# A change to a kernel

A Trainium2 kernel in raw Bass. Each change is traced through the code before it is run; then its result is given, and at the end why.

## The inputs

From the reference program:

~~~python
kernel_name = 'mk_hybrid_d1_jaxref_r8_a47c65'
~~~

The reference program's inputs, by name, type and shape:

~~~text
L0_attn_a_hidden_states: float32 [2, 512, 256]
L0_attn_a_w_qkv: float32 [768, 256]
L0_attn_a_b_qkv: float32 [768]
L0_attn_a_w_out: float32 [256, 256]
L0_attn_a_b_out: float32 [256]
L0_attn_b_q_kernel: float32 [16, 256, 128]
L0_attn_b_kv_kernel: float32 [2, 8, 256, 128]
L0_attn_b_out_kernel: float32 [16, 128, 256]
L0_attn_b_q_norm_scale: float32 [128]
L0_attn_b_k_norm_scale: float32 [128]
L0_ffn_wg_router: float32 [32, 256]
L0_ffn_w_gate: float32 [32, 256, 176]
L0_ffn_w_up: float32 [32, 256, 176]
L0_ffn_w_down: float32 [32, 176, 256]
L0_ffn_ws_gate: float32 [256, 352]
L0_ffn_ws_up: float32 [256, 352]
L0_ffn_ws_down: float32 [352, 256]
~~~

## The kernel

This version passes the check below. Parts that the changes do not touch are left out, as marked.

~~~python
from contextlib import ExitStack
import concourse.bass as bass
import numpy as np
from concourse import mybir
ALU = mybir.AluOpType
ACT = mybir.ActivationFunctionType
F32 = mybir.dt.float32
F32R = mybir.dt.float32r
BF16 = mybir.dt.bfloat16
I32 = mybir.dt.int32
U16 = mybir.dt.uint16
U32 = mybir.dt.uint32
X = mybir.AxisListType.X
P = 128
D = 256
DC = D // P
TOK = 1024
TILES = TOK // P
# ... lines 19 to 21 left out
E = 32
TOP_K = 6
F_EXP = 176
F_SH = 352
CAP = 2 * (TOK * TOP_K // E)
SLOTS = E * CAP
ST = 2
MAIN = ST * P
assert CAP == MAIN + P
MOST_FULL = min(E, (TOK * TOP_K) // (MAIN + 1))
ROW = 320
ID = D + E
SPARE = ST * P
# ... lines 35 to 45 stand in the diff
LOGITS, PICKS, GATES, PLACES = range(1, 5)
FULL = 1 + BATCHES * PLACES
NOWHERE = 1.0e6
# ... lines 49 to 51 left out
HD = 128
WINDOW = 128
assert WINDOW == P
# ... lines 55 to 81 left out
def program(nc, x_in, w_qkv_a, b_qkv_a, w_out_a, b_out_a, w_qkv_b, w_out_b, q_scale, k_scale, w_router,
            w_shared, w_gate_up, w_down, identity_in, before_in, rope_in, mask_in, slot_rows, expert_out, out):
    with ExitStack() as ctx:
# ... lines 85 to 98 left out
        raw = sb("raw", [P, 2, DC * GU + 2 * D])
        identity = sb("identity", [P, P])
        before = sb("before", [P, 2, P], BF16)
# ... lines 102 to 121 left out
        over = sb("over", [P, OVER])
        def part(start, *shape):
# ... lines 124 to 169 left out
        gate_sb, h_sb = gate_h[:, 0], gate_h[:, 1]
        weights_in = [raw[:, 1], raw[:, 0], third_raw]
# ... lines 172 to 185 left out
        bank = [ctx.enter_context(nc.psum_tensor(f"bank{k}", [P, 512], F32)) for k in range(8)]
# ... lines 187 to 221 left out
        def rsqrt_step(k, steps, value, eps, scale, n, work):
            v, y, t = (work[:, m, 0:n] for m in (2, 0, 1))
            steps.wait()
            if k == 0:
                op = nc.vector.tensor_scalar(v, value, scale, eps, ALU.mult, ALU.add)
# ... lines 227 to 229 left out
            elif k == 2:
                op = nc.vector.tensor_scalar(y.bitcast(I32), t.bitcast(I32), -1.0, RSQRT_MAGIC,
                                             ALU.mult, ALU.add)
            elif k % 3 == 0:
                op = nc.vector.scalar_tensor_tensor(t, v, -0.5, y, ALU.mult, ALU.mult)
            elif k % 3 == 1:
                op = nc.vector.tensor_tensor(t, t, y, ALU.mult)
            else:
                op = nc.vector.scalar_tensor_tensor(y, t, 1.5, y, ALU.add, ALU.mult)
            steps.did(op)
        def normalising(steps, first, ready, place=BT):
            tiles = [x_tok[:, bass.ds(first + i, 1), :].rearrange("p o d -> p (o d)") for i in range(BT)]
# ... lines 242 to 250 left out
            for i in range(BT):
                yield nc.vector.tensor_scalar(xn[:, place + i, 0:D], tiles[i], mean_var[:, i, 0:1],
                                              row_rstd[:, 0, i:i + 1], ALU.subtract, ALU.mult).then_inc(ready, 1)
# ... lines 254 to 264 left out
        def matmul3(out, hi, lo, rhs_hi, rhs_lo, start, stop):
            nc.tensor.matmul(out, hi, rhs_lo, start=start, stop=False)
            nc.tensor.matmul(out, lo, rhs_hi, start=False, stop=False)
            return nc.tensor.matmul(out, hi, rhs_hi, start=False, stop=stop)
# ... lines 269 to 275 left out
        def places(n, start, *shape):
            size = int(np.prod(shape))
            return [halves[:, k, start:start + n * size].rearrange("p (k n) -> p k n", k=n) for k in range(2)], \
                start + n * size
        (wf_hi, wf_lo), at = places(2, 0, SW)
        (h_hi, h_lo), at = places(2, at, SEQ)
# ... lines 282 to 287 stand in the diff
                    sp.wait_ge(s["whi"], j - 1)
                    sp.wait_ge(s["wlo"], j - 1)
                sp.dma_start(raw[:, j % 2, 0:SW], w_shared[j]).then_inc((s["raw0"], s["raw1"])[j % 2], 16)
        rows_of = token_rows.rearrange("(e r) d -> e r d", r=CAP)
        def expert_traffic(sp, layer, sums):
# ... lines 293 to 295 left out
            dns = (s["dn0"], s["dn1"], s["dn2"])
            row_view = rows_of[:, 0:MAIN, :].rearrange("e (p m) d -> e p (m d)", m=ST)
            def gate_up(e):
                if e >= RING:
                    sp.wait_ge(s["ewlo"], e - RING + 1)
                elif e < 2:
                    sp.wait_ge(s["wlo"], e + 2)
                sp.dma_start(weights_in[e % RING][:, 0:DC * GU], w_gate_up[e]).then_inc(gus[e % RING], 16)
            def down(e):
                if e >= RING:
                    sp.wait_ge(s["dn_mm"], e - RING + 1)
# ... lines 307 to 314 stand in the diff
                    sp.wait_ge(s["taken"], e - 1)
                sp.dma_start(rows_in[:, e % 2].rearrange("p m d -> p (m d)"), row_view[e]).then_inc(ins[e % 2], 16)
            for e in range(2):
# ... lines 318 to 340 left out
        def sums_back(sp, layer, sums):
            sp.wait_ge(all_added, layer + 1)
            for b in range(BATCHES):
                tiles = slice(BT * b, BT * (b + 1))
                for t, of in ((x_tok, sums[0]), (odd_sums, sums[1])):
                    sp.dma_start(t[:, tiles, :], of[b * SEQ:(b + 1) * SEQ, :].rearrange("(i p) d -> p i d", p=P)) \
# ... lines 347 to 396 left out
        def attention_a_pe(pe):
            pe.wait_ge(x_loaded, 32)
            with pe.Fori(0, BATCHES) as b:
                pe.wait_ge(a["xn"], BT * b + BT)
                transpose_batch(a["xnT"])
                pe.wait_ge(a["whi"], 1)
# ... lines 403 to 453 left out
        def ffn_pe(pe, s, first_xn):
# ... lines 455 to 491 left out
            def up(j, h):
                u = 2 * j + h
                tok = slice(h * SEQ, (h + 1) * SEQ)
                if h == 0:
                    pe.wait_ge(s["whi"], j + 1)
# ... lines 497 to 501 left out
                for c in range(DC):
                    w = slice(c * P, (c + 1) * P)
# ... lines 504 to 508 left out
                for c in range(DC):
                    w = slice(D + c * P, D + (c + 1) * P)
# ... lines 511 to 513 left out
            def down(j, h):
# ... lines 515 to 517 left out
                for m in range(DC):
                    w = slice(2 * D + m * P, 2 * D + (m + 1) * P)
# ... lines 520 to 522 left out
            up(0, 0)
            count_earlier(1)
            for u in range(1, 2 * SHT):
                up(u // 2, u % 2)
# ... lines 527 to 538 left out
            def turn_rows(e):
# ... lines 540 to 544 left out
                for c in range(DC):
                    for m in range(ST):
                        last = nc.tensor.transpose(bank[e % 2][:, c * MAIN + m * P:c * MAIN + (m + 1) * P],
                                                   rows_in[:, e % 2, m, c * P:(c + 1) * P], identity[:, :])
                last.then_inc(s["t_mm"], 1)
# ... lines 550 to 558 stand in the diff
                pe.wait_ge(s["whi"], e + SHT + 1)
                pe.wait_ge(s["ewlo"], e + 1)
                pe.wait_ge(s["thi"], e + 1)
# ... lines 562 to 574 stand in the diff
                if e >= 2:
                    pe.wait_ge(s["copied"], ST * (e - 1))
# ... lines 577 to 585 stand in the diff
            turn_rows(1)
            for e in range(E):
                gate_up(e)
                if e + 2 < E:
                    turn_rows(e + 2)
# ... lines 591 to 597 stand in the diff
                                               rows_in[:, 0, 0, c * P:(c + 1) * P], identity[:, :])
                last.then_inc(s["t_mm"], 1)
            turn_more(0)
            down_rows(E - 1)
            count = pe.value_load(full_count[0:1, 0:1], min_val=1, max_val=MOST_FULL)
            with pe.Fori(0, count) as j:
                pe.wait_ge(s["whi"], j + (E + SHT + 1))
# ... lines 605 to 620 stand in the diff
            pe.wait_ge(bb["whi"], 2 * DC)
            pe.wait_ge(bb["wlo"], 2 * DC)
            pe.wait_ge(wb_loaded, 32)
# ... lines 624 to 628 left out
            def project(t, c):
# ... lines 630 to 640 left out
                for k in range(DC):
                    x = slice((t % BT) * P, (t % BT + 1) * P)
# ... lines 643 to 708 left out
            for t in range(TILES):
                more = t + 1 < TILES
# ... lines 711 to 738 left out
        def attention_a_act(act):
            act.wait_ge(wa_loaded, 32)
            nc.scalar.activation(wa_hi, w_raw_a, ACT.Copy).then_inc(a["whi"], 1)
            act.wait_ge(const_loaded, 64)
            nc.scalar.activation(wr_hi[:, :, :], w_raw_router, ACT.Copy).then_inc(a["whi"], 1)
            with act.Fori(0, BATCHES) as b:
                for c in range(DC):
                    act.wait_ge(a["xnT"], DC * b + c + 1)
                    nc.scalar.activation(xT_hi[:, c, 0:SEQ], bank[c][:, :], ACT.Copy).then_inc(a["xhi"], 1)
# ... lines 748 to 757 left out
                def copy_probs(q):
                    act.wait_ge(a["pt_mm"], BT * b + q + 1)
                    nc.scalar.activation(pT_a[:, :, q * P:(q + 1) * P], split(bank[2 + q % 2][:, :], BT),
                                         ACT.Copy).then_inc(a["pt"], 1)
# ... lines 762 to 770 left out
        def ffn_act(act, layer):
            s = f[layer]
            def split_tokens(hb):
                for c in range(DC):
                    act.wait_ge(s["xnT"], DC * hb + c + 1)
                    nc.scalar.activation(xT_hi[:, c, hb * SEQ:(hb + 1) * SEQ], bank[2 * hb + c][:, :], ACT.Copy) \
                        .then_inc(s["xhi"], 1)
                act.wait_ge(s["route_mm"], 3 * hb + 1)
                nc.scalar.activation(hid[:, hb, :], bank[6 + hb][:, :], ACT.Copy).then_inc(s["logitT"], 1)
            def shared_weights(j):
# ... lines 781 to 783 left out
                nc.scalar.activation(wf_hi[:, j % 2, :], raw[:, j % 2, 0:SW], ACT.Copy).then_inc(s["whi"], 1)
            def exponentials(hb):
                act.wait_ge(s["routed"], LOGITS + PLACES * hb)
                tiles = slice(BT * hb, BT * hb + BT)
# ... lines 788 to 794 left out
            for u in range(2 * SHT):
# ... lines 796 to 803 left out
                nc.scalar.activation(h_hi[:, h, :], hid[:, h, :], ACT.Copy).then_inc(s["hhi"], 1)
                if h == 0 and 1 <= j < SHT - 1:
                    shared_weights(j + 1)
            for h in range(2):
                act.wait_ge(s["d_mm"], s.earlier["d_mm"] + 2 * (SHT - 1) + h + 1)
                nc.scalar.activation(yT[:, 0, h * SEQ:(h + 1) * SEQ], bank[2 * h][:, :], ACT.Copy) \
                    .then_inc(s["y0"], 1)
            def split_gate_up(e):
# ... lines 812 to 819 stand in the diff
                    act.wait_ge(s["eu_mm"], e - 1)
                nc.scalar.activation(xe_hi[:, e % 2, :], bank[e % 2][:, :], ACT.Copy).then_inc(s["thi"], 1)
            def silu(e):
# ... lines 823 to 827 left out
                nc.scalar.activation(gate_sb[:, e % 2, :], bank[2 + e % 2][:, :], ACT.Silu).then_inc(s["gate"], 1)
            def copy_result(e):
                par = e % 2
                act.wait_ge(s["dn_mm"], e + 1)
                act.wait_ge(s["taken"], e + 1)
                if e >= 2:
                    act.wait_ge((s["out0"], s["out1"])[par], 16 * ST * (e // 2))
                for m in range(ST):
                    nc.scalar.activation(rows_out[:, par, m, :], bank[6 + par][:, m * D:(m + 1) * D], ACT.Copy,
# ... lines 837 to 845 left out
                if e + 2 < E:
                    split_gate_up(e + 2)
                    split_rows(e + 2)
# ... lines 849 to 857 stand in the diff
                nc.scalar.activation(both[:, :, 0:P], split(bank[0][:, :], DC)[:, :, 0:P], ACT.Copy) \
# ... lines 859 to 865 stand in the diff
            more_rows(0)
            more_down(0)
            copy_result(E - 1)
            count = act.value_load(full_count[0:1, 0:1], min_val=1, max_val=MOST_FULL)
            with act.Fori(0, count) as j:
# ... lines 871 to 886 stand in the diff
            nc.scalar.activation(pause[:, :], expert_ids[:, 0:1], ACT.Copy)
        def attention_b_act(act):
            act.wait_ge(wb_loaded, 32)
            w_raw = split(w_raw_b, DC)
            for c in range(DC):
                nc.scalar.activation(halves[:, 0, c * WB:(c + 1) * WB], w_raw[:, c, 0:WB], ACT.Copy) \
                    .then_inc(bb["whi"], 1)
                nc.scalar.activation(wb(0, c, CHUNKS - 1), w_raw[:, c, WB:QKV_B], ACT.Copy).then_inc(bb["whi"], 1)
            KQ = K_CHUNKS + Q_CHUNKS
            def round_rows(b):
                for c in range(DC):
                    act.wait_ge(bb["xnT"], DC * b + c + 1)
                    nc.scalar.activation(xT_hi[:, c, 0:SEQ], bank[c][:, :], ACT.Copy).then_inc(bb["xhi"], 1)
            def square(t, c):
                act.wait_ge(bb["proj"], CHUNKS * t + c + 1)
                src = bank[c % 2][:, :]
                if c < KQ:
# ... lines 904 to 906 left out
                    for h in range(CH):
                        of = slice(h * HD, (h + 1) * HD)
                        last = nc.scalar.activation(squares[:, c % 2, of], src[:, of], ACT.Square,
                                                    accum_out=ss[:, t % 2, c * CH + h:c * CH + h + 1])
                    last.then_inc(bb["sq"], 1)
                else:
                    k = (c - KQ) * CH * HD
                    nc.scalar.activation(v_b[:, t % 3, k:k + CH * HD], src, ACT.Copy).then_inc(bb["v"], 1)
            def copy_transposed(t, m):
# ... lines 916 to 921 left out
                nc.scalar.activation(dst, split(bank[2][:, :], CH), ACT.Copy).then_inc(bb["t"], 1)
            def exponentials(t, g):
                n = NKV * t + g
                keys = slice(0 if t % BT else P, 2 * P)
# ... lines 926 to 934 left out
            def copy_probs(t, g):
# ... lines 936 to 939 left out
                k = slice(0 if t % BT else 1, 2)
                nc.scalar.activation(pT_b[:, n % 2, k, :], split(bank[3][:, :], 2)[:, k, :],
                                     ACT.Copy).then_inc(bb["pt"], 1)
            def copy_encoded(t, g):
# ... lines 944 to 946 left out
                nc.scalar.activation(encT[:, 2 * g:2 * g + 2, :], split(bank[7][:, 0:D], 2),
                                     ACT.Copy).then_inc(bb["e"], 1)
# ... lines 949 to 954 left out
            for t in range(TILES):
                more = t + 1 < TILES
# ... lines 957 to 981 left out
        def attention_a_dve(dve):
            dve.wait_ge(x_loaded, 32)
            normalise(Steps(dve, a["step"]), 0, a["xn"])
            dve.wait_ge(a["whi"], 1)
            nc.vector.tensor_tensor(wa_lo, w_raw_a, wa_hi.bitcast(F32), ALU.subtract).then_inc(a["wlo"], 1)
            dve.wait_ge(const_loaded, 64)
            dve.wait_ge(a["whi"], 2)
            nc.vector.tensor_tensor(wr_lo[:, :, :], w_raw_router, wr_hi[:, :, :].bitcast(F32), ALU.subtract) \
                .then_inc(a["wlo"], 1)
            with dve.Fori(0, BATCHES) as b:
                steps = Steps(dve, a["step"], b * STEPS_A + STEPS_LN)
                for c in range(DC):
                    dve.wait_ge(a["xhi"], DC * b + c + 1)
                    nc.vector.tensor_tensor(xT_lo[:, c, 0:SEQ], bank[c][:, :], xT_hi[:, c, 0:SEQ].bitcast(F32),
                                            ALU.subtract).then_inc(a["xlo"], 1)
# ... lines 997 to 1028 left out
        def ffn_dve(dve, layer, x_ready, x_count, between=None):
            s = f[layer]
            steps = Steps(dve, s["step"])
            def split_tokens(hb):
                for c in range(DC):
                    dve.wait_ge(s["xhi"], DC * hb + c + 1)
                    tok = slice(hb * SEQ, (hb + 1) * SEQ)
                    nc.vector.tensor_tensor(xT_lo[:, c, tok], bank[2 * hb + c][:, :],
                                            xT_hi[:, c, tok].bitcast(F32), ALU.subtract).then_inc(s["xlo"], 1)
            def shared_weights(j):
                dve.wait_ge(s["whi"], j + 1)
                nc.vector.tensor_tensor(wf_lo[:, j % 2, :], raw[:, j % 2, 0:SW],
                                        wf_hi[:, j % 2, :].bitcast(F32), ALU.subtract).then_inc(s["wlo"], 1)
            def less_maximum(hb):
                of = slice(BT * hb, BT * hb + BT)
# ... lines 1044 to 1049 left out
            def routing(hb):
                tiles = range(BT * hb, BT * hb + BT)
                of = slice(BT * hb, BT * hb + BT)
# ... lines 1053 to 1089 left out
                nc.vector.tensor_tensor(xn[:, place:place + BT, D:ID], route[:, 2, of], spread(small[:, 2, of], E),
                                        ALU.mult).then_inc(s["routed"], 1)
# ... lines 1092 to 1127 left out
            for m in range(ST + 1):
                steps.did(nc.vector.tensor_scalar(unfilled[:, :, m], fill, slot_of[:, m:m + 1], spare[:, m:m + 1],
                                                  ALU.is_le, ALU.mult))
            steps.did(nc.vector.tensor_scalar(fuller[:, 1, :], expert_ids[:, :], -1.0, float(E), ALU.mult,
# ... lines 1132 to 1134 left out
            steps.did(nc.vector.tensor_tensor(fuller[:, 1, :], fuller[:, 0, :], fuller[:, 1, :], ALU.mult))
            for r in range(ROUNDS):
# ... lines 1137 to 1139 left out
                if r < ROUNDS - 1:
                    steps.wait()
                    steps.did(nc.vector.scalar_tensor_tensor(fuller[:, 1, :], fuller[:, 1, :], best[:, 7:8],
                                                             fuller[:, 1, :], ALU.is_lt, ALU.mult))
# ... lines 1144 to 1146 left out
            steps.did(nc.vector.tensor_scalar(full_ids[:, :], full_top[:, :], -1.0, float(E), ALU.mult,
# ... lines 1148 to 1152 left out
            for u in range(2 * SHT):
# ... lines 1154 to 1158 left out
                nc.vector.tensor_tensor(hid[:, h, :], gated[:, h, :], bank[5][:, :], ALU.mult) \
# ... lines 1160 to 1163 left out
                nc.vector.tensor_tensor(h_lo[:, h, :], hid[:, h, :], h_hi[:, h, :].bitcast(F32),
                                        ALU.subtract).then_inc(s["hlo"], 1)
# ... lines 1166 to 1175 left out
            def split_rows(e):
                if e >= 2:
                    dve.wait_ge(s["eu_mm"], e - 1)
                dve.wait_ge(s["thi"], e + 1)
                nc.vector.tensor_tensor(xe_lo[:, e % 2, :], bank[e % 2][:, :], xe_hi[:, e % 2, :].bitcast(F32),
                                        ALU.subtract).then_inc(s["tlo"], 1)
            def take(e):
                par = e % 2
                dve.wait_ge((s["in0"], s["in1"])[par], 16 * (e // 2) + 16)
                nc.vector.tensor_copy(gates[:, e, :], rows_in[:, par, :, D + e])
                nc.vector.tensor_tensor(row_ids[:, e, :], rows_in[:, par, :, ID], unfilled[:, e, 0:ST],
                                        ALU.max).then_inc(s["taken"], 1)
            def hidden(e):
                par = e % 2
                dve.wait_ge(s["gate"], e + 1)
                dve.wait_ge(s["eu_mm"], e + 1)
                if e >= 2:
# ... lines 1193 to 1208 stand in the diff
                split_rows(e)
                take(e)
            for e in range(E):
                hidden(e)
                if e + 2 < E:
                    split_gate_up(e + 2)
                    split_rows(e + 2)
                    take(e + 2)
# ... lines 1217 to 1231 stand in the diff
                nc.vector.tensor_copy(gates[:, E, 0:1], rows_in[:, 0, 0, bass.ds(D + e, 1)])
                nc.vector.tensor_tensor(third_id[:, :], rows_in[:, 0, 0, ID:ID + 1],
                                        unfilled[:, bass.ds(e, 1), ST], ALU.max).then_inc(s["taken"], 1)
            dve.wait_ge(s["ewlo"], E)
            more_gate_up(0)
            more_rows(0)
            take_more(0, first=True)
            count = dve.value_load(full_count[0:1, 0:1], min_val=1, max_val=MOST_FULL)
# ... lines 1240 to 1248 stand in the diff
            for c in range(DC if between else 0):
                between(c)
            for b in range(BATCHES):
                add_sums(dve, layer, b)
        def split_weights_b(c):
            w_raw = split(w_raw_b, DC)
            nc.vector.wait_ge(bb["whi"], 2 * c + 2)
            part_hi = halves[:, 0, c * WB:(c + 1) * WB]
            nc.vector.tensor_tensor(halves[:, 1, c * WB:(c + 1) * WB], w_raw[:, c, 0:WB],
                                    part_hi.bitcast(F32), ALU.subtract).then_inc(bb["wlo"], 1)
            nc.vector.tensor_tensor(wb(1, c, CHUNKS - 1), w_raw[:, c, WB:QKV_B],
                                    wb(0, c, CHUNKS - 1).bitcast(F32), ALU.subtract).then_inc(bb["wlo"], 1)
        def attention_b_dve(dve):
# ... lines 1262 to 1266 left out
            def rest_of_rows(b):
                for c in range(DC):
                    dve.wait_ge(bb["xhi"], DC * b + c + 1)
                    nc.vector.tensor_tensor(xT_lo[:, c, 0:SEQ], bank[c][:, :], xT_hi[:, c, 0:SEQ].bitcast(F32),
                                            ALU.subtract).then_inc(bb["xlo"], 1)
# ... lines 1272 to 1275 left out
            def rotate(t, c, newton):
# ... lines 1277 to 1283 left out
                nc.vector.tensor_tensor(rope_a[:, c % 2], heads, cos, ALU.mult)
                newton()
                for half in range(2):
                    to = slice(half * HD // 2, (half + 1) * HD // 2)
                    of = slice((1 - half) * HD // 2, (2 - half) * HD // 2)
                    sin = tables[:, tab + 1, t % BT, to].unsqueeze(1).to_broadcast([P, CH, HD // 2])
                    last = nc.vector.tensor_tensor(rope_b[:, c % 2, :, to], heads[:, :, of], sin, ALU.mult)
# ... lines 1291 to 1293 left out
            def maximum(t, g, newton):
                n = NKV * t + g
                first = 0 if t % BT else P
                keys = slice(first, 2 * P)
                dve.wait_ge(bb["s_mm"], n + 1)
                nc.vector.memset(turn[:, :], 0.0)
                for h in range(2):
                    of = slice(2 * P * h + first, 2 * P * (h + 1))
                    steps.did(nc.vector.tensor_tensor_reduce(
                        out=s_b[:, n % 2, h, keys], in0=bank[5 + n % 2][:, of],
# ... lines 1304 to 1307 left out
                nc.vector.scalar_tensor_tensor(nb[:, n % 4, :], mx[:, n % 4, :], -1.0,
                                               rqs[:, t % 2, 2 * g:2 * g + 2], ALU.mult, ALU.mult) \
# ... lines 1310 to 1359 left out
            for t in range(TILES):
                more = t + 1 < TILES
# ... lines 1362 to 1390 left out
            assert steps.n == STEPS_B, steps.n
# ... lines 1392 to 1399 left out
        def make_tables(pool):
            pool.wait_ge(rope_loaded, 16 * 7)
            pool.wait_ge(f[0]["hlo"], 2 * SHT)
            for k in range(4):
                nc.gpsimd.tensor_tensor(tables[:, k], rope_raw[:, k % 2],
                                        scales_raw[:, k, :].unsqueeze(1).to_broadcast([P, BT, HD]), ALU.mult) \
                    .then_inc(bb["tab"], 1)
        def ffn_pool(pool, layer, sums, between=None):
            s = f[layer]
            pool.wait_ge(s["routed"], 1)
            nc.gpsimd.memset(third_raw[:, DC * GU + D:], 0.0).then_inc(s["zeroed"], 1)
            for i in range(TILES):
                if i % BT == 0:
                    pool.wait_ge(s["routed"], PLACES * (i // BT + 1))
                for k in range(TOP_K):
                    nc.gpsimd.indirect_dma_start(
                        out=token_rows, out_offset=bass.IndirectOffsetOnAxis(ap=slot_ids[:, i, k:k + 1], axis=0),
# ... lines 1417 to 1420 left out
            def add_rows(e):
                k, par = e // 2, e % 2
                outs = (s["out0"], s["out1"])[par]
# ... lines 1424 to 1426 left out
                for m in range(ST):
                    nc.gpsimd.indirect_dma_start(
                        out=sums[par], out_offset=bass.IndirectOffsetOnAxis(ap=row_ids[:, e, m:m + 1], axis=0),
                        in_=rows_out[:, par, m, :], in_offset=None, bounds_check=TOK + SPARE - 1,
                        compute_op=ALU.add).then_inc(outs, 16)
            pool.wait_ge(x_stored, 16 * (layer + 1))
            nc.gpsimd.memset(h_sb[:, :, MAIN:2 * MAIN], 0.0).then_inc(s["zeroed"], 1)
            def load_more(j, first=False):
                e = pool.value_load(full_ids[0:1, bass.ds(j, 1)], min_val=0, max_val=E - 1)
                if first:
                    pool.wait_ge(s["ewlo"], E - 2)
# ... lines 1438 to 1440 left out
                else:
                    pool.wait_ge(s["ewlo"], j + E)
# ... lines 1443 to 1446 left out
                nc.gpsimd.tensor_tensor(pool_turn[:, :], expert_ids[:, 0:1], expert_ids[:, 0:1], ALU.add) \
                    .then_inc(s["ids"], 1)
                landed = weights_in[(E - 3) % RING]
# ... lines 1450 to 1459 stand in the diff
            for e in range(E - 2):
                add_rows(e)
            load_more(0, first=True)
            for e in range(E - 2, E):
                add_rows(e)
            count = pool.value_load(full_count[0:1, 0:1], min_val=1, max_val=MOST_FULL)
            with pool.Fori(0, count) as j:
# ... lines 1467 to 1472 left out
                nc.gpsimd.tensor_tensor(pool_turn[:, :], expert_ids[:, 0:1], expert_ids[:, 0:1], ALU.add) \
                    .then_inc(s["ids"], 1)
                nc.gpsimd.indirect_dma_start(
# ... lines 1476 to 1482 stand in the diff
            nc.gpsimd.tensor_tensor(pool_turn[:, :], expert_ids[:, 0:1], expert_ids[:, 0:1],
                                    ALU.add).then_inc(all_added, 1)
        @block.gpsimd
        def _(pool):
# ... lines 1487 to 1490 left out
            for t, pattern, base, by in (
                    (slot_of[:, 0:ST], [[1, ST]], 0, ST), (slot_of[:, ST:ST + 1], [[1, 1]], MAIN, 1),
# ... lines 1493 to 1498 left out
            with pool.Fori(0, BATCHES) as b:
                pool.wait_ge(a["xn"], BT * b + BT)
                xt = x_tok[:, bass.ds(BT * b, BT), :]
# ... lines 1502 to 1506 left out
            for t in range(TILES):
                for c in range(KQ):
# ... lines 1509 to 1517 left out
                    if c == K_CHUNKS:
                        pool.wait_ge(bb["rk"], t + 1)
                        pool.wait_ge(bb["rot"], n)
                        for k in range(K_CHUNKS):
                            scale = rk[:, t % 2, k * CH:(k + 1) * CH].rearrange("p (i h) -> p i h", i=2)
                            nc.gpsimd.tensor_tensor(roped[k], roped[k],
                                                    scale.unsqueeze(3).to_broadcast([P, 2, CH // 2, HD]),
                                                    ALU.mult).then_inc(bb["krot"], 1)
            ffn_pool(pool, 1, sums_1)
def constants():
    one = np.uint16(0x3F80)
    identity = np.eye(P, dtype=np.float32)
    before = np.stack([np.triu(np.full((P, P), one), 1), np.full((P, P), one)], 1)
    frac = np.arange(0, HD, 2, dtype=np.float32) / HD
    angle = np.arange(SEQ, dtype=np.float32)[:, None] / np.float32(10000.0) ** frac
    cos, sin = np.cos(angle), np.sin(angle)
    rope = np.stack([np.concatenate([cos, cos], 1), np.concatenate([-sin, sin], 1)])
    rope = np.ascontiguousarray(rope.reshape(2, BT, P, HD).transpose(2, 0, 1, 3)).astype(np.float32)
    q, s = np.arange(P)[:, None], np.arange(P)[None, :]
    mask = np.stack([np.where(s > q, 0, MASKED), np.where(s <= q, 0, MASKED)], 1).astype(np.float32)
    return identity, before, rope, mask
def kernel(L0_attn_a_hidden_states, L0_attn_a_w_qkv, L0_attn_a_b_qkv, L0_attn_a_w_out, L0_attn_a_b_out,
           L0_attn_b_q_kernel, L0_attn_b_kv_kernel, L0_attn_b_out_kernel, L0_attn_b_q_norm_scale,
           L0_attn_b_k_norm_scale, L0_ffn_wg_router, L0_ffn_w_gate, L0_ffn_w_up, L0_ffn_w_down,
# ... lines 1542 to 1544 left out
    def arr(t):
        return np.asarray(t)
    x = arr(L0_attn_a_hidden_states)
    kv = arr(L0_attn_b_kv_kernel)
    w_qkv_b = np.concatenate([kv[0], arr(L0_attn_b_q_kernel), kv[1]])
    w_qkv_b = w_qkv_b.transpose(1, 0, 2).reshape(DC, P, QKV_B).transpose(1, 0, 2)
    pad = SHT * P - F_SH
    def hidden_tiles(w):
        w = np.pad(arr(w), ((0, 0), (0, pad)))
# ... lines 1554 to 1564 stand in the diff
        "w_qkv_a": arr(L0_attn_a_w_qkv).T,
        "b_qkv_a": arr(L0_attn_a_b_qkv).reshape(6, P).T,
        "w_out_a": arr(L0_attn_a_w_out).T,
        "b_out_a": arr(L0_attn_a_b_out),
        "w_qkv_b": w_qkv_b,
        "w_out_b": arr(L0_attn_b_out_kernel),
        "q_scale": arr(L0_attn_b_q_norm_scale),
        "k_scale": arr(L0_attn_b_k_norm_scale),
# ... lines 1573 to 1579 stand in the diff
        "mask": mask,
    }
    arrays = {f"in_{n}": np.ascontiguousarray(v) for n, v in arrays.items()}
# ... lines 1583 to 1590 left out
    return r.results[0]["out_x"].reshape(x.shape)
~~~

## The check

Each version is built for the chip and then run in the instruction-level simulator with its race detector on. The run must end, and the outputs must be finite and agree with the reference within bounds. A version can fail by a data race, a semaphore race, a deadlock, NaN or inf, wrong values, a read of memory that it has not written, or a refusal by the build. The simulator fills memory that was never written with NaN and refuses most reads of bytes that still belong to an earlier tile.

## Change 1, to the kernel above

~~~diff
--- before.py
+++ after.py
@@ -35,11 +35,11 @@
 ZERO = 3072
 CLEARED = 16 * (SLOTS * ROW // P // ZERO + 2 * 3)
 ROUNDS = (MOST_FULL + 7) // 8
-F_TAIL = F_EXP - P
-TAIL_UP = 64
-assert 0 < F_TAIL <= TAIL_UP - 16 and P == TAIL_UP + F_TAIL + 16
-TAIL = TAIL_UP + F_TAIL
-GU = 3 * P
+F_HALF = F_EXP // 2
+GU = 2 * F_EXP
+F_TAIL = P // 2
+F_MAIN = F_EXP - F_TAIL
+assert F_HALF < F_MAIN <= P and F_TAIL < F_MAIN
 RING = 3
 SHT = (F_SH + P - 1) // P
 SW = 3 * D
@@ -282,6 +282,20 @@
         (we_hi, we_lo), at = places(2, at, DC * GU)
         (xe_hi, xe_lo), at = places(2, at, DC * MAIN)
         assert at <= DC * WB
+        def stationary(weights, c, part):
+            if part < 2:
+                return weights[:, (2 * c + part) * F_MAIN:(2 * c + part + 1) * F_MAIN]
+            return weights[:, 2 * DC * F_MAIN + c * P:2 * DC * F_MAIN + (c + 1) * P]
+        def natural(weights):
+            by_half = weights[:, 0:DC * GU].rearrange("p (c k n) -> p c k n", c=DC, k=2)
+            return by_half[:, :, :, 0:F_MAIN], by_half[:, :, :, F_MAIN:F_EXP]
+        def sorted_parts(weights):
+            return [t.rearrange("p (c k n) -> p c k n", c=DC, k=2)
+                    for t in (weights[:, 0:2 * DC * F_MAIN], weights[:, 2 * DC * F_MAIN:DC * GU])]
+        def down_pieces(w, of):
+            more = F_MAIN - F_HALF
+            return ((w[0:F_HALF, 0:D], of[:, 0:D]), (w[F_HALF:F_MAIN, 0:D], of[0:more, D:2 * D]),
+                    (w[0:F_TAIL, D:2 * D], of[more:F_HALF, D:2 * D]))
         def shared_loads(sp, s, first=0, end=SHT):
             for j in range(first, end):
                 if j >= 2:
@@ -307,8 +321,8 @@
                 elif e == RING - 1:
                     sp.wait_ge(s["zeroed"], 1)
                 w = weights_in[e % RING][:, DC * GU:]
-                sp.dma_start(w[:, 0:D], w_down[e, 0:P, :]).then_inc(dns[e % RING], 16)
-                sp.dma_start(w[0:F_TAIL, D:2 * D], w_down[e, P:F_EXP, :]).then_inc(dns[e % RING], 16)
+                for to, of in down_pieces(w, w_down[e]):
+                    sp.dma_start(to, of).then_inc(dns[e % RING], 16)
             def rows(e):
                 if e >= 2:
                     sp.wait_ge(s["t_mm"], e - 1)
@@ -550,9 +564,8 @@
             def hidden_part(out, par, part, n):
                 for c in range(DC):
                     x = slice(c * MAIN, c * MAIN + n)
-                    w = slice(c * GU + part * P, c * GU + (part + 1) * P)
-                    last = matmul3(out, we_hi[:, par, w], we_lo[:, par, w], xe_hi[:, par, x], xe_lo[:, par, x],
-                                   c == 0, c == DC - 1)
+                    last = matmul3(out, stationary(we_hi[:, par], c, part), stationary(we_lo[:, par], c, part),
+                                   xe_hi[:, par, x], xe_lo[:, par, x], c == 0, c == DC - 1)
                 return last
             def gate_up(e):
                 par = e % 2
@@ -562,13 +575,13 @@
                 pe.wait_ge(s["tlo"], e + 1)
                 if e >= 2:
                     pe.wait_ge(s["h"], e - 1)
-                hidden_part(bank[2 + par][:, 0:MAIN], par, 0, MAIN)
+                hidden_part(bank[2 + par][0:F_MAIN, 0:MAIN], par, 0, MAIN)
                 hidden_part(bank[2 + par][:, MAIN:2 * MAIN], par, 2, MAIN).then_inc(s["eg_mm"], 1)
-                hidden_part(bank[4 + par][:, 0:MAIN], par, 1, MAIN).then_inc(s["eu_mm"], 1)
+                hidden_part(bank[4 + par][0:F_MAIN, 0:MAIN], par, 1, MAIN).then_inc(s["eu_mm"], 1)
             def down_rows(e):
                 par = e % 2
                 w = weights_in[e % RING][:, DC * GU:]
-                pe.wait_ge((s["dn0"], s["dn1"], s["dn2"])[e % RING], 32 * (e // RING) + 32)
+                pe.wait_ge((s["dn0"], s["dn1"], s["dn2"])[e % RING], 48 * (e // RING) + 48)
                 if e == 0:
                     pe.wait_ge(s["zeroed"], 2)
                 pe.wait_ge(s["h"], e + 1)
@@ -577,9 +590,9 @@
                 for m in range(ST):
                     of = slice(m * D, (m + 1) * D)
                     x = slice(m * P, (m + 1) * P)
-                    nc.tensor.matmul(bank[6 + par][:, of], h_sb[:, par, x], w[:, 0:D], start=True, stop=False)
+                    nc.tensor.matmul(bank[6 + par][:, of], h_sb[0:F_MAIN, par, x], w[0:F_MAIN, 0:D], start=True, stop=False)
                     x = slice(MAIN + m * P, MAIN + (m + 1) * P)
-                    last = nc.tensor.matmul(bank[6 + par][:, of], h_sb[0:TAIL, par, x], w[0:TAIL, D:2 * D],
+                    last = nc.tensor.matmul(bank[6 + par][:, of], h_sb[0:F_MAIN, par, x], w[0:F_MAIN, D:2 * D],
                                             start=False, stop=True)
                 last.then_inc(s["dn_mm"], 1)
             turn_rows(0)
@@ -591,7 +604,7 @@
                 if e:
                     down_rows(e - 1)
             def turn_more(j):
-                pe.wait_ge(s["more"], 64 * j + 64)
+                pe.wait_ge(s["more"], 80 * j + 80)
                 pe.wait_ge(s["tlo"], j + E)
                 for c in range(DC):
                     last = nc.tensor.transpose(bank[0][:, c * MAIN:c * MAIN + P],
@@ -605,16 +618,16 @@
                 pe.wait_ge(s["ewlo"], j + (E + 1))
                 pe.wait_ge(s["tlo"], j + (E + 1))
                 pe.wait_ge(s["h"], j + E)
-                hidden_part(bank[2][:, 0:P], 0, 0, P)
+                hidden_part(bank[2][0:F_MAIN, 0:P], 0, 0, P)
                 hidden_part(bank[2][:, MAIN:MAIN + P], 0, 2, P).then_inc(s["eg_mm"], 1)
-                hidden_part(bank[4][:, 0:P], 0, 1, P).then_inc(s["eu_mm"], 1)
+                hidden_part(bank[4][0:F_MAIN, 0:P], 0, 1, P).then_inc(s["eu_mm"], 1)
                 turn_more(j + 1)
                 pe.wait_ge(s["dcopy"], j + 1)
                 pe.wait_ge(s["h"], j + (E + 1))
                 pe.wait_ge(s["copied"], j + ST * E)
                 w = weights_in[0][:, DC * GU:]
-                nc.tensor.matmul(bank[6][:, 0:D], h_sb[:, 0, 0:P], w[:, 0:D], start=True, stop=False)
-                nc.tensor.matmul(bank[6][:, 0:D], h_sb[0:TAIL, 0, MAIN:MAIN + P], w[0:TAIL, D:2 * D],
+                nc.tensor.matmul(bank[6][:, 0:D], h_sb[0:F_MAIN, 0, 0:P], w[0:F_MAIN, 0:D], start=True, stop=False)
+                nc.tensor.matmul(bank[6][:, 0:D], h_sb[0:F_MAIN, 0, MAIN:MAIN + P], w[0:F_MAIN, D:2 * D],
                                  start=False, stop=True).then_inc(s["dn_mm"], 1)
         def attention_b_pe(pe):
             KQ = K_CHUNKS + Q_CHUNKS
@@ -812,8 +825,9 @@
                 act.wait_ge((s["gu0"], s["gu1"], s["gu2"])[e % RING], 16 * (e // RING) + 16)
                 if e >= 2:
                     act.wait_ge(s["eu_mm"], e - 1)
-                nc.scalar.activation(we_hi[:, e % 2, :], weights_in[e % RING][:, 0:DC * GU], ACT.Copy) \
-                    .then_inc(s["whi"], 1)
+                for to, of in zip(sorted_parts(we_hi[:, e % 2]), natural(weights_in[e % RING])):
+                    last = nc.scalar.activation(to, of, ACT.Copy)
+                last.then_inc(s["whi"], 1)
             def split_rows(e):
                 act.wait_ge(s["t_mm"], e + 1)
                 if e >= 2:
@@ -849,9 +863,11 @@
             landed = weights_in[(E - 3) % RING]
             assert (E - 3) % RING == 2 and (E - 2) % RING == 0
             def more_gate_up(j):
-                act.wait_ge(s["more"], 64 * j + 64)
+                act.wait_ge(s["more"], 80 * j + 80)
                 act.wait_ge(s["eu_mm"], j + (E - 1))
-                nc.scalar.activation(we_hi[:, 0, :], landed[:, 0:DC * GU], ACT.Copy).then_inc(s["whi"], 1)
+                for to, of in zip(sorted_parts(we_hi[:, 0]), natural(landed)):
+                    last = nc.scalar.activation(to, of, ACT.Copy)
+                last.then_inc(s["whi"], 1)
             def more_rows(j):
                 act.wait_ge(s["t_mm"], j + (E + 1))
                 both = split(xe_hi[:, 0, :], DC)
@@ -859,7 +875,7 @@
                     .then_inc(s["thi"], 1)
             def more_down(j):
                 act.wait_ge(s["dn_mm"], j + (E - 1))
-                nc.scalar.activation(weights_in[0][:, DC * GU:], landed[:, DC * GU:], ACT.Copy) \
+                nc.scalar.activation(weights_in[0][0:F_MAIN, DC * GU:], landed[0:F_MAIN, DC * GU:], ACT.Copy) \
                     .then_inc(s["dcopy"], 1)
             copy_result(E - 2)
             more_gate_up(0)
@@ -871,16 +887,18 @@
                 act.wait_ge(s["eg_mm"], j + (E + 1))
                 nc.scalar.activation(split(gate_sb[:, 0, :], 2)[:, :, 0:P], split(bank[2][:, :], 2)[:, :, 0:P],
                                      ACT.Silu).then_inc(s["gate"], 1)
-                act.wait_ge(s["more"], 64 * j + 128)
+                act.wait_ge(s["more"], 80 * j + 160)
                 act.wait_ge(s["eu_mm"], j + (E + 1))
-                nc.scalar.activation(we_hi[:, 0, :], landed[:, 0:DC * GU], ACT.Copy).then_inc(s["whi"], 1)
+                for to, of in zip(sorted_parts(we_hi[:, 0]), natural(landed)):
+                    last = nc.scalar.activation(to, of, ACT.Copy)
+                last.then_inc(s["whi"], 1)
                 more_rows(j + 1)
                 act.wait_ge(s["dn_mm"], j + (E + 1))
                 act.wait_ge(s["taken"], j + (E + 1))
                 act.wait_ge(s["out0"], 16 * j + 16 * ST * (E // 2))
                 nc.scalar.activation(rows_out[:, 0, 0, :], bank[6][:, 0:D], ACT.Copy, scale=gates[:, E, 0:1]) \
                     .then_inc(s["copied"], 1)
-                nc.scalar.activation(weights_in[0][:, DC * GU:], landed[:, DC * GU:], ACT.Copy) \
+                nc.scalar.activation(weights_in[0][0:F_MAIN, DC * GU:], landed[0:F_MAIN, DC * GU:], ACT.Copy) \
                     .then_inc(s["dcopy"], 1)
             act.wait_ge(s["ewlo"], count + (E + 1))
             act.wait_ge(s["tlo"], count + (E + 1))
@@ -1193,16 +1211,18 @@
                     dve.wait_ge(s["dn_mm"], e - 1)
                 if e == 0:
                     dve.wait_ge(s["zeroed"], 2)
-                nc.vector.tensor_tensor(h_sb[:, par, 0:MAIN], gate_sb[:, par, 0:MAIN], bank[4 + par][:, 0:MAIN],
-                                        ALU.mult)
+                nc.vector.tensor_tensor(h_sb[0:F_MAIN, par, 0:MAIN], gate_sb[0:F_MAIN, par, 0:MAIN],
+                                        bank[4 + par][0:F_MAIN, 0:MAIN], ALU.mult)
                 nc.vector.tensor_tensor(h_sb[0:F_TAIL, par, MAIN:2 * MAIN], gate_sb[0:F_TAIL, par, MAIN:2 * MAIN],
-                                        bank[2 + par][TAIL_UP:TAIL, MAIN:2 * MAIN], ALU.mult).then_inc(s["h"], 1)
+                                        bank[2 + par][F_TAIL:P, MAIN:2 * MAIN], ALU.mult).then_inc(s["h"], 1)
             def split_gate_up(e):
                 dve.wait_ge(s["whi"], e + SHT + 1)
                 if e >= 2:
                     dve.wait_ge(s["eu_mm"], e - 1)
-                nc.vector.tensor_tensor(we_lo[:, e % 2, :], weights_in[e % RING][:, 0:DC * GU],
-                                        we_hi[:, e % 2, :].bitcast(F32), ALU.subtract).then_inc(s["ewlo"], 1)
+                for to, of, hi in zip(sorted_parts(we_lo[:, e % 2]), natural(weights_in[e % RING]),
+                                      sorted_parts(we_hi[:, e % 2])):
+                    last = nc.vector.tensor_tensor(to, of, hi.bitcast(F32), ALU.subtract)
+                last.then_inc(s["ewlo"], 1)
             split_gate_up(0)
             split_gate_up(1)
             for e in range(2):
@@ -1217,15 +1237,16 @@
             landed = weights_in[(E - 3) % RING]
             def more_gate_up(j):
                 dve.wait_ge(s["whi"], j + (E + SHT + 1))
-                nc.vector.tensor_tensor(we_lo[:, 0, :], landed[:, 0:DC * GU], we_hi[:, 0, :].bitcast(F32),
-                                        ALU.subtract).then_inc(s["ewlo"], 1)
+                for to, of, hi in zip(sorted_parts(we_lo[:, 0]), natural(landed), sorted_parts(we_hi[:, 0])):
+                    last = nc.vector.tensor_tensor(to, of, hi.bitcast(F32), ALU.subtract)
+                last.then_inc(s["ewlo"], 1)
             def more_rows(j):
                 dve.wait_ge(s["thi"], j + (E + 1))
                 nc.vector.tensor_tensor(split(xe_lo[:, 0, :], DC)[:, :, 0:P], split(bank[0][:, :], DC)[:, :, 0:P],
                                         split(xe_hi[:, 0, :].bitcast(F32), DC)[:, :, 0:P],
                                         ALU.subtract).then_inc(s["tlo"], 1)
             def take_more(j, first=False):
-                dve.wait_ge(s["more"], 64 * j + 64)
+                dve.wait_ge(s["more"], 80 * j + 80)
                 if not first:
                     dve.wait_ge(s["ids"], 3 * j)
                 e = dve.value_load(full_ids[0:1, bass.ds(j, 1)], min_val=0, max_val=E - 1)
@@ -1240,9 +1261,10 @@
             with dve.Fori(0, count) as j:
                 dve.wait_ge(s["gate"], j + (E + 1))
                 dve.wait_ge(s["eu_mm"], j + (E + 1))
-                nc.vector.tensor_tensor(h_sb[:, 0, 0:P], gate_sb[:, 0, 0:P], bank[4][:, 0:P], ALU.mult)
+                nc.vector.tensor_tensor(h_sb[0:F_MAIN, 0, 0:P], gate_sb[0:F_MAIN, 0, 0:P], bank[4][0:F_MAIN, 0:P],
+                                        ALU.mult)
                 nc.vector.tensor_tensor(h_sb[0:F_TAIL, 0, MAIN:MAIN + P], gate_sb[0:F_TAIL, 0, MAIN:MAIN + P],
-                                        bank[2][TAIL_UP:TAIL, MAIN:MAIN + P], ALU.mult).then_inc(s["h"], 1)
+                                        bank[2][F_TAIL:P, MAIN:MAIN + P], ALU.mult).then_inc(s["h"], 1)
                 more_gate_up(j + 1)
                 more_rows(j + 1)
                 take_more(j + 1)
@@ -1450,10 +1472,8 @@
                 pool.dma_start(landed[:, 0:DC * GU],
                                w_gate_up[bass.ds(e, 1)].rearrange("o p n -> p (o n)")).then_inc(s["more"], 16)
                 w = landed[:, DC * GU:]
-                for part_of, cols in ((slice(0, P), slice(0, D)), (slice(P, F_EXP), slice(D, 2 * D))):
-                    pool.dma_start(w[0:part_of.stop - part_of.start, cols],
-                                   w_down[bass.ds(e, 1), part_of, :].rearrange("o p d -> p (o d)")) \
-                        .then_inc(s["more"], 16)
+                for to, of in down_pieces(w, w_down[bass.ds(e, 1)].rearrange("o p n -> p (o n)")):
+                    pool.dma_start(to, of).then_inc(s["more"], 16)
                 pool.dma_start(rows_in[:, 0, 0, :], rows_of[bass.ds(e, 1), MAIN:CAP, :]
                                .rearrange("o p d -> p (o d)")).then_inc(s["more"], 16)
             pool.wait_ge(s["routed"], FULL)
@@ -1476,7 +1496,7 @@
                     out=sums[0], out_offset=bass.IndirectOffsetOnAxis(ap=row_ids[:, E, 0:1], axis=0),
                     in_=rows_out[:, 0, 0, :], in_offset=None, bounds_check=TOK + SPARE - 1,
                     compute_op=ALU.add).then_inc(s["out0"], 16)
-            pool.wait_ge(s["more"], 64 * count + 64)
+            pool.wait_ge(s["more"], 80 * count + 80)
             pool.wait_ge(s["out0"], 16 * count + 16 * ST * (E // 2))
             pool.wait_ge(s["out1"], 16 * ST * (E // 2))
             pool.wait_ge(s["ids"], 3 * count + 1)
@@ -1554,11 +1574,9 @@
         return w.reshape(DC, P, SHT, P).transpose(2, 1, 0, 3).reshape(SHT, P, D)
     w_shared = np.concatenate([hidden_tiles(L0_ffn_ws_gate), hidden_tiles(L0_ffn_ws_up),
                                np.pad(arr(L0_ffn_ws_down), ((0, pad), (0, 0))).reshape(SHT, P, D)], 2)
-    gate, up = arr(L0_ffn_w_gate), arr(L0_ffn_w_up)
-    tail = ((0, 0), (0, 0), (0, TAIL_UP - F_TAIL))
-    w_gate_up = np.concatenate([gate[:, :, :P], up[:, :, :P], np.pad(gate[:, :, P:], tail),
-                                np.pad(up[:, :, P:], tail)], 2)
+    w_gate_up = np.concatenate([arr(L0_ffn_w_gate), arr(L0_ffn_w_up)], 2)
     w_gate_up = w_gate_up.reshape(E, DC, P, GU).transpose(0, 2, 1, 3).reshape(E, P, DC * GU)
+    w_down = arr(L0_ffn_w_down).reshape(E, 2, F_HALF, D).transpose(0, 2, 1, 3).reshape(E, F_HALF, 2 * D)
     identity, before, rope, mask = constants()
     arrays = {
         "x": x.reshape(TOK, D),
@@ -1573,7 +1591,7 @@
         "w_router": np.pad(arr(L0_ffn_wg_router).T, ((0, 0), (0, P - E))),
         "w_shared": w_shared,
         "w_gate_up": w_gate_up,
-        "w_down": arr(L0_ffn_w_down),
+        "w_down": w_down,
         "identity": identity,
         "before": before,
         "rope": rope,
~~~

### Trace

1. The diff in order.
 - Constants: F_HALF=88, GU 384→352, F_TAIL 48→64, F_MAIN=112; TAIL_UP and TAIL go. DC*GU goes 768→704, so `raw` goes from 2x1280 to 2x1216 columns.
 - Helpers `stationary`, `natural`, `sorted_parts`, `down_pieces` are added.
 - SP `down`: three DMAs instead of two on dn0..dn2.
 - PE: `hidden_part` weights, outputs in banks 2..5 cut to 112 partitions, dn wait 32→48, down matmuls over 112 rows, `more` 64→80; the same in the loop.
 - ACT: two-piece copies into `we_hi`, `more` waits, `more_down` limited to 112 rows.
 - DVE: `h_sb` products on 112 and 64 partitions, two-piece `we_lo`, `more` wait.
 - Pool: three down DMAs on `more`, final wait 80*count+80.
 - Host: `w_gate_up` without padding, `w_down` as [E, 88, 512].

2. Asserts: 88 < 112 <= 128 and 64 < 112 hold. `assert at <= DC * WB` had 1536 columns for the expert weight halves and now has 1408, so the total falls. SBUF use shrinks.

3. Weight order. Host rows per chunk c are gate 0..175, then up 0..175: 352 = GU. `natural` on 704 columns gives c=2, k=2, n=176, cut to 0:112 and 112:176. `sorted_parts` gives 0:448 as 2x2x112 and 448:704 as 2x2x64. Shapes agree pairwise. `stationary` part 0, c=1 is 224:336, which is sorted (c=1, k=0). Part 1, c=1 is 336:448. Part 2, c=0 is 448:576, the gate tail then the up tail; c=1 is 576:704. The order is right, and part 2 puts gate tail on partitions 0:64 and up tail on 64:128.

4. Down weights. Host row r holds hidden r in columns 0:256 and 88+r in 256:512. The pieces: w[0:88, 0:D] is hidden 0..87; w[88:112, 0:D] from of[0:24, D:] is 88..111; w[0:64, D:2D] from of[24:88, D:] is 112..175. Shapes are 88, 24 and 64 rows. This matches h rows: main 0..111, tail 112..175. Nothing is dropped or repeated, also in the Pool form `rearrange("o p n -> p (o n)")`, which gives [88, 512].

5. Counts. dn: three times 16 = 48 per expert. e=0 waits 48, e=3 waits 96, e=31 is in slot 1, e//3=10, waits 528 = 11*48. Slot 1 has e=1,4,..,31, 11 loads. `more`: gate_up 16, down 48, rows 16 = 80. Load 0 reaches 80, load j+1 reaches 80j+160; with count loop loads the total is 80*(count+1), equal to Pool's last wait. Every printed 64-step became 80: turn_more, more_gate_up, the loop's ACT wait, take_more, Pool's end. These close.

6. Can a reader start when only the first of two ACT or DVE pieces is done? The increment sits on the last piece. The Trainium skill on PSUM says the ACT and DVE queues are strict FIFO, so the second piece is the later one; `square` (ACT) and `hidden` (DVE) rely on a trailing increment in the same way. Both pieces stand behind the `eu_mm` wait that frees `we_hi`/`we_lo`. The pieces do not read each other.

7. Does Silu read unwritten PSUM? It reads `bank[2 + e % 2][:, :]`, but part 0 writes only partitions 0:112 of columns 0:256. Partitions 112:128 hold older values. Attention A and the token transposes filled banks 2 and 3 over all 128 partitions: `split_tokens` reads `bank[2 * hb + c][:, :]` for hb=1, c=0..1. The bytes are written and finite. The resulting gate_sb rows 112:128 are read by nobody: the product uses 0:F_MAIN. Bank 4+par is read on 0:112 only. PE writes to that bank come before `eg_mm`, so no concurrent access appears.

8. Accumulation bits. Part 0 finishes with c=DC-1 before part 2's start clears the bank's bits; part 1 is in another bank. The finished partial sums keep their data.

9. Operands. The tail product reads SBUF partitions 0:64 and PSUM 64:128, one PSUM input, 64 partitions each. The four-dimensional pieces have three free dims, the form that Pool's `[P, 2, CH // 2, HD]` multiply also has. Stationary widths 112 and 128, moving width 256, contraction 112: inside the 128 and 512 limits.

10. Tail matmul reads `h_sb[0:F_MAIN, ...]` columns MAIN.., rows 64:112 of which come from Pool's memset over all partitions, waited by `zeroed` 2. It also reads w[64:112, D:2D], which no expert DMA writes. For the third slot the memset on `third_raw[:, DC * GU + D:]` covers it. For the two `raw` slots the columns are 960:1216, formerly 1024:1280 on rows 48:112. A NaN there times zero would be NaN, so earlier use of `raw` has to have filled it. The lines that fill these columns of `raw` are left out; the needed range moved down by 64 columns along with the slot's end. The printed code shows no gap.

11. Overlap with the shared weights. The down part starts at column 704, while shared loads use 0:768. Can down(0) overwrite raw[:, 1, 704:768] before its split? `down` has no wait of its own for e<2. `gate_up(e)` waits `wlo` e+2: for e=0 that covers j=0,1 (raw 1), for e=1 it covers j=2 (raw 0). If SP issues gate_up(e) ahead of down(e), the same queue holds down(e) behind that wait. The body of `for e in range(2)` is left out. With the order in which the helpers are defined, gate_up first, it closes.

12. `more_down` copies landed[0:112, 704:1216]; rows 64:112 of the tail columns are the memset zeros. The matmul in the loop reads 0:112 of both halves. Closed.

13. Weighing: layout, counts and shapes agree in each place. The riskiest new access is the down DMA into raw columns 704:768, ordered by `sp.wait_ge(s["wlo"], e + 2)` when gate_up is issued first; the second is the stale tail rows in `raw`. No certain fault stands in the printed lines, so the forecast is a pass, with what is left out as the remaining risk, chiefly a race on that overlap.

Verdict before the run: it passes the check (chance of passing: 70 in 100).

### Result

The version passed the check. It also gave the right result on a Trainium2 chip.

## Why change 1 passed

A near version read memory that it had not written, or went out of bounds:

~~~text
RuntimeError: Attempt to read data for sbuf tensor over (id: 35) accessed memory that's partially uninitialized
~~~

From that version to this one:

~~~diff
--- before.py
+++ after.py
@@ -876,5 +876,5 @@
             def more_down(j):
                 act.wait_ge(s["dn_mm"], j + (E - 1))
-                nc.scalar.activation(weights_in[0][:, DC * GU:], landed[:, DC * GU:], ACT.Copy) \
+                nc.scalar.activation(weights_in[0][0:F_MAIN, DC * GU:], landed[0:F_MAIN, DC * GU:], ACT.Copy) \
                     .then_inc(s["dcopy"], 1)
             copy_result(E - 2)
@@ -899,5 +899,5 @@
                 nc.scalar.activation(rows_out[:, 0, 0, :], bank[6][:, 0:D], ACT.Copy, scale=gates[:, E, 0:1]) \
                     .then_inc(s["copied"], 1)
-                nc.scalar.activation(weights_in[0][:, DC * GU:], landed[:, DC * GU:], ACT.Copy) \
+                nc.scalar.activation(weights_in[0][0:F_MAIN, DC * GU:], landed[0:F_MAIN, DC * GU:], ACT.Copy) \
                     .then_inc(s["dcopy"], 1)
             act.wait_ge(s["ewlo"], count + (E + 1))
~~~

The place most easily broken is `more_down`. It copies the down weights from `landed`, which is `weights_in[(E - 3) % RING]`; the assert makes that slot 2, so `third_raw`. The old load `w[:, 0:D]` from `w_down[e, 0:P, :]` filled all 128 partitions of the first D down columns.

Now `down_pieces` writes those columns on partitions 0:88 and 88:112 only, from SP and from Pool alike. The memset `third_raw[:, DC * GU + D:]` covers only the last D columns, 960:1216. On partitions 112:128, columns 704:960 therefore have no writer in the printed lines.

Both copies here stop at the last written row: `landed[0:F_MAIN, DC * GU:]`. The near version differs only in taking all partitions there. Its message reports a partially uninitialized read of tensor `over`. The line placing `third_raw` in `over` is left out, but the two changed copies read only `landed`, which is `third_raw`, and nothing else differs between the failing and the passing version. Which copy stopped the run is not named; likely the first, `more_down(0)`.

The consumers need no more: the loop's matmuls read `w[0:F_MAIN, 0:D]` and `w[0:F_MAIN, D:2 * D]`. Tail rows 64:112 come from the memset. The rule, every byte that such a copy reads must have been written, is the check's, and the message applies it.

The trace in hindsight. The forecast was right, but the decisive point was only half argued. Step 12 closes `more_down` by rows 64:112 of the tail columns; it quotes the limit of 112 yet never names partitions 112:128 of columns 704:960, which the near run hit. Step 4's row counts, 88, 24 and 64, already gave that gap.

Step 1, "outputs in banks 2..5 cut to 112 partitions", is false: part 2 still writes `bank[2 + par][:, MAIN:2 * MAIN]`, 128 partitions. Its other numbers, and those of steps 3 to 5, recount correctly. Step 7's "PE writes to that bank come before `eg_mm`" is true of bank 2+par but not of bank 4+par, which the sentence before it names: part 1 is issued after `eg_mm` and increments `eu_mm`, and it is the `eu_mm` wait in `hidden` that orders that read.

Step 13, "The riskiest new access is the down DMA into raw columns 704:768", named another place. Steps 10 and 11 rested on left-out lines, the filling of `raw` and the body of `for e in range(2)`; the pass settles both for the checker.

To carry over. When a DMA that fills a staging buffer is cut to fewer partitions, check every later whole-tile copy of that buffer, per column range, against the partitions that DMAs and memsets still write.
